# A change to a kernel

A Trainium2 kernel in raw Bass. Each change is traced through the code before it is run; then its result is given, and at the end why.

## The inputs

The reference program's inputs, by name, type and shape:

~~~text
x: float32 [4, 512, 512]
fside_BxS2xS2_0: float32 [4, 512, 512]
ctx_1024: float32 [4, 512, 256]
L0_attn_q_weight: float32 [512, 512]
L0_attn_k_weight: float32 [512, 512]
L0_attn_v_weight: float32 [512, 512]
L0_attn_o_weight: float32 [512, 512]
L0_attn_q_bias: float32 [512]
L0_attn_k_bias: float32 [512]
L0_attn_v_bias: float32 [512]
L0_attn_o_bias: float32 [512]
L0_ffn_router_w: float32 [8, 512]
L0_ffn_w1: float32 [2048, 512]
L0_ffn_b1: float32 [2048]
L0_ffn_w2: float32 [512, 2048]
L0_ffn_b2: float32 [512]
~~~

## The kernel

This version passes the check below. Parts that the changes do not touch are left out, as marked.

~~~python
from contextlib import ExitStack
import concourse.bass as bass
from concourse import mybir
F32, BF16, F16, U32 = mybir.dt.float32, mybir.dt.bfloat16, mybir.dt.float16, mybir.dt.uint32
ALU, ACT, AX = mybir.AluOpType, mybir.ActivationFunctionType, mybir.AxisListType
RMAX = bass.bass_isa.ReduceOp.max
P = 128
B, S, D = 4, 512, 512
T = B * S
NT = T // P
CT = D // P
HEADS, DH = 32, 16
CHUNK = 64
NC = T // CHUNK
GH = 4
NG = HEADS // GH
NI = B * NG
KB = S // P
QMAX = 7.0
ROUND = 12582912.0
TWO_ONES = 1.0 + 0x3F80 / 2.0 ** 23
LN_EPS = 1e-5
W_TOP, H_TOP = 2.0 ** 14, 2.0 ** 15
X_NORM = 23.0
HALVES = ((0, 0), (0, 1), (1, 0))
E, CAP, FF = 8, 128, 2048
SLOTS = E * CAP
ST = SLOTS // P
FT = FF // P
FFH = D // 2
EPS = 1e-6
Q8 = 127.0
RING = 4
MROW = 96
Q_PARTS = (0, 0, 0, 1, 1, 2)
K_PARTS = (0, 1, 2, 0, 1, 0)
class Own:
    def __init__(self, eng, sem):
        self.eng, self.sem, self.n = eng, sem, 0
    def __call__(self, ins):
        self.n += 1
        ins.then_inc(self.sem, 1)
        self.eng.wait_ge(self.sem, self.n)
def decoder_kernel(nc, x, fside, ctxw, wq, wk, wv, wo, bq, bk, bv, bo, router, w1, b1, w2, b2, out):
    ctx = ExitStack()
    with ctx:
        def sb(name, shape, dt=F32):
            return ctx.enter_context(nc.sbuf_tensor(name, shape, dt))
        def sem(name):
            return ctx.enter_context(nc.semaphore(name))
        def dram(name, shape, dt=F32):
            return nc.dram_tensor(name, shape, dt, kind="Internal").ap()
        slab = [sb(f"slab{i}", [P, 8192]) for i in range(5)]
        X = slab[0][:, :].rearrange("p (t d) -> p t d", d=D)
        HT = slab[1][:, :].rearrange("p (b c t) -> p b c t", b=B, c=CT)
        QT = slab[2][:, 0:4096].bitcast(BF16).rearrange("p (b c t) -> p b c t", b=B, c=CT)
        QTF = slab[2][:, 0:4096].bitcast(BF16)
        XF = [slab[2][:, 4096:6144], slab[2][:, 6144:8192], slab[1][:, 6144:8192]]
        SPLIT = slab[1][:, 0:6144].bitcast(BF16).rearrange("p (r s t) -> p r s t", r=2, s=3)
        WT3 = slab[3][:, 0:6144].rearrange("p (m i o) -> p m i o", m=3, i=CT)
        WR = slab[4][:, 0:4096].rearrange("p (r o d) -> p r o d", r=2, o=CT)
        WI = slab[4][:, 4096:6144].bitcast(BF16).rearrange("p (r o d) -> p r o d", r=2, o=CT)
        WTMP = slab[4][:, 6144:8192].rearrange("p (o d) -> p o d", o=CT)
        V = slab[4][:, :].rearrange("p (b g k c) -> p b g k c", b=B, g=NG, k=KB)
        CBB = slab[3][:, :].rearrange("p (t d) -> p t d", d=D)
        QP = slab[2][:, 0:4096].bitcast(BF16).rearrange("p (r h q) -> p r h q", r=RING, h=GH)
        KP = slab[2][:, 4096:8192].bitcast(BF16).rearrange("p (r h q) -> p r h q", r=RING, h=GH)
        PROB = slab[3][:, :].rearrange("p (k h q) -> p k h q", k=KB, h=GH)
        CTX = slab[1][:, :].rearrange("p (g q) -> p g q", q=S)
        H2 = slab[1][:, :].rearrange("p (t d) -> p t d", d=D)
        DIN = (D, FFH)
        def tiles(n, lo, width, dt=F32):
            a = slab[n][:, lo:lo + (width * 4 if dt == F32 else width * 2)]
            a = a if dt == F32 else a.bitcast(dt)
            return a.rearrange("p (t d) -> p t d", t=4)
        def turned(n, lo, w):
            return slab[n][:, lo:lo + w * 2].bitcast(BF16).rearrange("p (i t) -> p i t", i=w // P)
        LSTEPS = 2 * B
        def chain(n):
            return n % 2
        def layer(n):
            return (n // 2) % 2
        def batch(n):
            return 2 * (n % 2) + n // 4
        def width(n):
            return DIN[layer(n)]
        OWN_SLAB = (2, 4)
        LW = [[tiles(3, 4096 * c + 2048 * a, DIN[a]) for a in range(2)] for c in range(2)]
        LA = [tiles(3, 4096 * c + 3072, FFH) for c in range(2)]
        LXQ = [[tiles(m, 0, w, BF16) for w in DIN] for m in OWN_SLAB]
        LWQ = [[tiles(m, 1024, w, BF16) for w in DIN] for m in OWN_SLAB]
        LXT = [[turned(m, 2048, w) for w in DIN] for m in OWN_SLAB]
        LWT = [[turned(m, 3072, w) for w in DIN] for m in OWN_SLAB]
        LXM = [slab[m][:, 2048:2560] for m in OWN_SLAB]
        LH = [tiles(m, 4096, D) for m in OWN_SLAB]
        DIAG = [slab[m][:, 6144:7680].rearrange("p (a d) -> p a d", a=3) for m in OWN_SLAB]
        ROWW = [slab[m][:, 7680:8192] for m in OWN_SLAB]
        def xin(n):
            return H2[:, 4 * batch(n):4 * batch(n) + 4] if layer(n) == 0 else LA[chain(n)]
        WRAW1 = slab[2][:, :].rearrange("p (j d) -> p j d", d=D)
        WRAW2 = slab[1][:, :].rearrange("p (o f) -> p o f", o=CT)
        def halves(ap, n):
            return ap.bitcast(F16).rearrange("p (s n f) -> p s n f", s=2, n=n)
        W1T, W2T = halves(slab[3][:, :], CT), halves(slab[4][:, :], FT)
        XG = slab[2][:, 0:4096].rearrange("p (t d) -> p t d", d=D)
        XGT = halves(slab[2][:, 4096:8192], CT)
        HID = [halves(slab[n][:, :], FT) for n in range(2)]
        SPREAD = slab[4][:, 0:DH * P]
        DENS, RECIP = slab[4][:, 2048:2560], slab[4][:, 2560:3072]
        EARLY = NI - RING
        ROWS_A = (B - 1) * NG * GH
        WB = sb("WB", [P, 4, CT, D], BF16)
        WOT = sb("WOT", [P, CT, D])
        HB = sb("HB", [P, 4, D])
        SWV, SWO = sb("SWV", [P, D]), sb("SWO", [P, D])
        identf, ones = sb("identf", [P, P]), sb("ones", [P, P])
        identb = sb("identb", [P, P], BF16)
        LWM = [HB[:, 0], HB[:, 1]]
        CXS = HB[:, 0:2]
        VST = HB[:, 2:4].rearrange("p r (k h c) -> p r k h c", k=KB, h=GH)
# ... lines 121 to 129 left out
        AQ, BQ = sb("AQ", [P, 2, CT, NC]), sb("BQ", [P, 2, CT, NC])
        NM = SWV[:, 144:144 + 16 * RING].rearrange("p (r n) -> p r n", r=RING)
        MS = SWV[:, 128:144].bitcast(BF16)
        MT = SWV[0:32, 0:128].bitcast(BF16).rearrange("p (a q) -> p a q", a=2)
# ... lines 134 to 141 left out
        def route(*shape, dt=F32):
            n = 1
            for d in shape:
                n *= d
            words = n if dt != BF16 else n // 2
            a = wbf[:, at[0]:at[0] + words]
            at[0] += words
            if dt != F32:
                a = a.bitcast(dt)
            names = "abcd"[:len(shape)]
            return a.rearrange(f"p ({' '.join(names)}) -> p {' '.join(names)}",
                               **{k: v for k, v in zip(names[1:], shape[1:])}) if len(shape) > 1 else a
        tri, onesb = route(P, dt=BF16), route(P, dt=BF16)
        RWT = route(CT, 32)
        LG, PR = route(NT, E), route(NT, E)
        mxl = route(NT)
        TOP, IDX = route(NT, E), route(NT, E, dt=U32)
        idxf = route(2, NT)
        iota8 = route(E, dt=F32)
        OH = route(2 * NT, E)
        OHB = route(2 * NT, E, dt=BF16)
        CUMA, CUMB, TOT = route(2 * NT, E), route(2 * NT, E), route(2 * NT, E)
# ... lines 164 to 168 left out
        META = route(NT, 4)
        SMETA = route(ST, 4)
        sid = route(ST, dt=U32)
        RWRAW = route(D)
        LGT = route(S)
        assert at[0] <= 4096
        b1col = sb("b1col", [P, FT])
        fsum = small["cmax"][:, 0:3]
        ftop = small["cmax"][:, 3:6]
        froot = small["cmax"][:, 6:8]
        fbound = small["cmax"][:, 8:10]
        fw = small["cmax"][:, 10:12]
        fback1, fhid, fback2 = (small["cmax"][:, n:n + 1] for n in (12, 13, 14))
        WBANK = (0, 1, 6, 7)
        b2row = WOT[:, 0]
        YR = WOT[:, 1:3]
        PS = ctx.enter_context(nc.psum_tensor("PS", [P, 8, 512], F32))
        WTRB = PS[:, 4:6, :].rearrange("p a b -> p (a b)").bitcast(BF16).rearrange("p (i o) -> p i o", i=CT)
        QKS = [dram(f"{n}_split", [3, NI, GH * DH, S], BF16) for n in "qk"]
        CVD = [dram(f"chunk_bias_rows{n}", [NC, D]) for n in range(2)]
        METAD = dram("slot_tokens", [SLOTS, 4])
        CBT = small["mn"][:, :].rearrange("p (c n) -> p c n", c=CT)
        DEN = dram("denominators", [NI * GH, S])
        BCN = B * CT * (S // CHUNK)
        def bc(ap):
            return ap.unsqueeze(2).broadcast_to([P, ap.shape[1], CHUNK])
        def by_chain(ap):
            return ap.rearrange("p (a b t) -> p a b t", a=2, b=2)
        def by_chunk(ap):
            return ap.rearrange("p (n k) -> p n k", k=CHUNK)
        def over_channels(ap):
            return ap[:, :].rearrange("p (b c n) -> p c b n", b=B, c=CT)
        Q_DVE, Q_ACT = 100, 28
        def quantised(lo, hi):
            a = slab[1][:, CHUNK * lo:CHUNK * hi]
            return a, by_chunk(a)
# ... lines 205 to 207 left out
        dve_own, pool_own = sem("dve_own"), sem("pool_own")
# ... lines 209 to 238 left out
        l_wmax, l_mm, l_h, l_silu, l_diagw = sem("l_wmax"), sem("l_mm"), sem("l_h"), sem("l_silu"), sem("l_diagw")
        x2_done, x2_out, w1_in, w2_in, b12_in, rw_in, meta_init = (
            sem(n) for n in ("x2_done", "x2_out", "w1_in", "w2_in", "b12_in", "rw_in", "meta_init"))
        lgt_ready, logit_tr, wt_tr, wt_out, rwt_ready, logit_mm, lg_ready, lg_exp = (
            sem(n) for n in ("lgt_ready", "logit_tr", "wt_tr", "wt_out", "rwt_ready", "logit_mm", "lg_ready", "lg_exp"))
        oh_ready, cum_ready, any_ready, rank_ready, dest_ready, meta_out, meta_in = (
            sem(n) for n in ("oh_ready", "cum_ready", "any_ready", "rank_ready", "dest_ready", "meta_out", "meta_in"))
        sid_ready, xg_zero = sem("sid_ready"), sem("xg_zero")
        xg_in = [sem(f"xg_in{t}") for t in range(ST)]
        sq_ready, b1_ready, f_top, f_scales, wt_lo, x_lo, gelu_done, hid_lo = (
            sem(n) for n in ("sq_ready", "b1_ready", "f_top", "f_scales", "wt_lo", "x_lo", "gelu_done", "hid_lo"))
        f1_mm, gelu_out, f2_mm, y_ready, y_out = (sem(n) for n in ("f1_mm", "gelu_out", "f2_mm", "y_ready", "y_out"))
        def steps(eng, body):
            for i in range(RING):
                body(i, i)
            with eng.Fori(1, NI // RING - 1) as n:
                for r in range(RING):
                    body(n * RING + r, r)
            for i in range(NI - RING, NI):
                body(i, i % RING)
        ORDER = [(0, 0), (1, 0), (0, 1), (1, 1), (2, 0), (2, 1), (3, 0), (3, 1)]
        DONE = {k: ORDER.index((k, 1)) for k in range(KB)}
        FIRST, TURNED = 12, 8
        TURN = [("S", 1 + (n + FIRST) // 16, (n + FIRST) % 16) for n in range(16)]
        TURN.insert(TURNED, ("M", 1, 0))
        LEAD = [(2 * s + (2 * s >= TURNED), 2 * s + 2 + (2 * s + 2 >= TURNED)) for s in range(8)]
        SBANK = (0, 1, 7)
        def previous(n):
            n -= {0: 2, 1: 2, 2: 5}.get(n, 3)
            return n % len(TURN), n // len(TURN)
        NORM_BANKS = 3 * SBANK + (2, 3, 4, 5) + SBANK
        SPREADS = {1: 1, 2: 1, 3: 1, 5: 1, 6: 1, 7: 1}
        def norm_banks(k):
            return 4 if k < 3 else 2
        def v_bank(t):
            return 4 * (1 - t // 2 % 2) + t % 2
        def exists(j):
            return not isinstance(j, int) or 0 <= j < NI
        def turns(i, lo=0, hi=len(TURN)):
            for n in range(lo, hi):
                kind, ahead, m = TURN[n]
                if exists(i + ahead):
                    yield kind, i + ahead, m, n
        def wait(eng, semaphore, value):
            if not isinstance(value, int) or value > 0:
                eng.wait_ge(semaphore, value)
# ... lines 285 to 288 left out
            def load_w(m):
                if m >= 2:
                    sp.dma_start(WR[:, m % 2], weights[m].rearrange("(o p) d -> p o d", p=P)).then_inc(w_in[m], 16)
                    return
                for g in range(2):
                    for h in range(GH):
                        sp.dma_start(WR[64 * g + h:64 * g + 64:GH, m % 2],
                                     weights[m].rearrange("(o g h j) d -> g h j o d", g=2, h=GH, j=DH)[g, h]
                                     ).then_inc(w_in[m], 16)
            def load_x(b):
                sp.dma_start(X[:, 4 * b:4 * b + 4], x[b].rearrange("(t p) d -> p t d", p=P)).then_inc(x_in[b], 16)
# ... lines 300 to 317 left out
            def load_qk(i, r):
                row = 0
                for count in (3, 2, 1):
                    for m, dst in enumerate((QP, KP)):
                        part = Q_PARTS[row // DH]
                        src = QKS[m][part:part + 1] if m == 0 else QKS[m][0:count]
                        src = src[:, bass.ds(i, 1)].rearrange("s a (j h) q -> j (s a) (h q)", h=GH)
                        if m == 0:
                            src = src.broadcast_to([DH, count, GH * S])
                        sp.dma_start(dst[row:row + DH * count, r].rearrange("p h q -> p (h q)"),
                                     src).then_inc(qk_in[r], 16)
                    row += DH * count
# ... lines 330 to 342 left out
            def send_maxima(j, r):
                wait(sp, mt_copied, j + 1)
                sp.dma_start(QP[MROW:MROW + 2, r % RING].rearrange("a h (t q) -> a (h t) q", t=4),
                             MT[:, r % 2]).then_inc(mrow_in[r % 2], 16)
            def send_context(i, r):
                sp.wait_ge(cx_copied, i + 1)
                g = (i - r % 2) // 2 if isinstance(i, int) else (i - r % 2) * S
                for h in range(GH):
                    p0 = 64 * (r % 2) + DH * h
                    dst = CTX[p0:p0 + DH, g] if isinstance(i, int) else slab[1][p0:p0 + DH, bass.ds((i - r % 2) * (S // 2), S)]
                    sp.dma_start(dst, CXS[32 * h:32 * h + DH, r % 2]).then_inc(cx_out[r % 2], 16)
                sp.dma_start(DEN[bass.ds(i * GH, GH)], CXS[DH:P:32, r % 2]).then_inc(cx_out[r % 2], 16)
            def body(i, r):
                if exists(i + 3):
                    wait(sp, st_ready, 8 * i)
                    load_qk(i + 3, (r + 3) % RING)
                if exists(i + 1):
                    send_maxima(i + 1, r + 1)
                if not (isinstance(i, int) and i == 0):
                    send_context(i - 1, (r - 1) % RING)
                if isinstance(i, int) and i == EARLY:
                    sp.dma_start(DENS[0:ROWS_A], DEN[0:ROWS_A]).then_inc(den_in[0], 16)
# ... lines 365 to 399 left out
        def _(pool):
# ... lines 401 to 407 left out
            nc.gpsimd.memset(rnd[:, 1:2], -ROUND).then_inc(consts, 1)
            def inv_std(lo, hi, k):
                pool.wait_ge(ve_ready, k)
                r, v, h = (by_chain(a[:, :])[:, :, lo:hi] for a in (rstd, ve, half))
                nc.gpsimd.tensor_tensor(r, v, h, ALU.pow).then_inc(rstd_ready, 1)
            def quantise(k):
                pool.wait_ge(tm_ready, k)
                nc.gpsimd.partition_all_reduce(tmaxb[:, :], tm[:, :], P, RMAX).then_inc(tmax_ready, 1)
            inv_std(0, 2, 1)
            for k, v in enumerate((bq, bk)):
                for g in range(2):
                    for h in range(GH):
                        pool.dma_start(bcol[64 * g + h:64 * g + 64:GH, k],
                                       v.rearrange("(o g h j) -> g h j o", g=2, h=GH, j=DH)[g, h],
                                       allow_slow_non_contiguous=True).then_inc(bcol_in, 16)
            quantise(1)
            def third(k):
                pool.wait_ge(qk_m, k + 1)
                nc.gpsimd.tensor_tensor(SPLIT[:, k % 2, 2], XF[k % 3], SPLIT[:, k % 2, 1],
                                        ALU.subtract).then_inc(qk_l, 1)
            pool.wait_ge(cbb_in, 32)
            for t in range(NT):
                if t % 2 == 0 and t:
                    third(t // 2 - 1)
                pool.wait_ge(v_scaled, t + 1)
                nc.gpsimd.tensor_tensor(V[:, t // KB, :, t % KB], HB[:, t % 4].rearrange("p (g c) -> p g c", g=NG),
                                        CBB[:, t].rearrange("p (g c) -> p g c", g=NG), ALU.add).then_inc(v_added, 1)
            third(7)
            pool.wait_ge(v_added, NT)
            own(nc.gpsimd.memset(VST[:, :, :, :, DH:32], 1.0))
            def body(i, r):
                wait(pool, pv_done, KB * (i - 1))
                src = slab[4][:, bass.ds(i * (KB * 64), KB * 64)].rearrange("p (k h j) -> p k h j", k=KB, h=GH)
                for k in range(KB):
                    ins = nc.gpsimd.tensor_copy(VST[:, r % 2, k, :, 0:DH], src[:, k])
                ins.then_inc(vst_ready, 1)
                if isinstance(i, int) and i in (EARLY, EARLY + 1):
                    n = 64 * (i - EARLY)
                    nc.gpsimd.tensor_copy(SPREAD.rearrange("p (r j) -> p r j", j=DH)[:, n:n + 64],
                                          identf[:, n:n + 64].unsqueeze(2).broadcast_to([P, 64, DH])).then_inc(consts, 1)
            steps(pool, body)
            quantise(2)
            pool.wait_ge(cbb_in, 64)
            for t in range(NT):
                pool.wait_ge(o_scaled, t + 1)
                nc.gpsimd.tensor_tensor(HB[:, t % 4], HB[:, t % 4], CBB[:, t], ALU.add).then_inc(o_added, 1)
            inv_std(0, 1, 2)
            own(nc.gpsimd.memset(ls[:, :], 0.5))
            def root(n):
                w = width(n) // P
                pool.wait_ge(l_ratio, n + 1)
                nc.gpsimd.tensor_tensor(lsi[:, 0:w], lr[:, 0:w], ls[:, 0:w], ALU.pow).then_inc(l_root, 1)
            def weight_diagonal(n):
                c = chain(n)
                pool.wait_ge(l_scale, n + 1)
                nc.gpsimd.tensor_tensor(DIAG[c][:, 2].rearrange("p (o q) -> p o q", q=P),
                                        identf[:, :].unsqueeze(1).broadcast_to([P, CT, P]),
                                        lsc[c][:, 1].unsqueeze(2).broadcast_to([P, CT, P]), ALU.mult).then_inc(l_diagw, 1)
# ... lines 466 to 475 left out
                                        pattern=[[1, P]], channel_multiplier=-1))
            own(nc.gpsimd.memset(onesb[:, :], 1.0))
            own(nc.gpsimd.iota(sid, pattern=[[0, ST]], base=T, channel_multiplier=0))
            own(nc.gpsimd.tensor_copy(SMETA[:, :, 0], sid))
            nc.gpsimd.memset(SMETA[:, :, 1:4], 0.0).then_inc(sid_ready, 1)
            own(nc.gpsimd.iota(dest, pattern=[[P, NT]], base=0, channel_multiplier=1))
            own(nc.gpsimd.tensor_copy(META[:, :, 0], dest))
            own(nc.gpsimd.iota(dest[:, 0:E], pattern=[[1, E]], base=0, channel_multiplier=0))
            nc.gpsimd.tensor_copy(iota8, dest[:, 0:E]).then_inc(sid_ready, 1)
            def largest(k, lo, hi):
                own(nc.gpsimd.partition_all_reduce(ftop[:, lo:hi], fsum[:, lo:hi], P, RMAX))
                own(nc.gpsimd.tensor_scalar(froot[:, k:k + 1], ftop[:, lo:lo + 1], 1e-30, None, ALU.max))
                nc.gpsimd.tensor_tensor(froot[:, k:k + 1], froot[:, k:k + 1], half[:, 0:1], ALU.pow).then_inc(f_top, 1)
            pool.wait_ge(sq_ready, 1)
            pool.wait_ge(b1_ready, 1)
            largest(0, 0, 2)
            pool.wait_ge(dest_ready, 1)
            pool.wait_ge(meta_init, 16)
            for t in range(NT):
                nc.gpsimd.indirect_dma_start(METAD, bass.IndirectOffsetOnAxis(dest[:, t:t + 1], 0), META[:, t], None,
                                             bounds_check=SLOTS - 1, oob_is_err=False).then_inc(meta_out, 16)
                if t == NT // 2:
                    pool.wait_ge(sq_ready, 2)
                    largest(1, 2, 3)
            pool.wait_ge(wt_tr, 16)
            nc.gpsimd.memset(XG, 0.0).then_inc(xg_zero, 1)
            pool.wait_ge(xg_zero, 1)
            pool.wait_ge(sid_ready, 3)
            pool.wait_ge(x2_out, 16 * B)
            rows = out.rearrange("b s d -> (b s) d")
            for t in range(ST):
                nc.gpsimd.indirect_dma_start(XG[:, t], None, rows, bass.IndirectOffsetOnAxis(sid[:, t:t + 1], 0),
                                             bounds_check=T - 1, oob_is_err=False).then_inc(xg_in[t], 16)
            for t in range(ST):
                pool.wait_ge(y_ready, t + 1)
                nc.gpsimd.indirect_dma_start(rows, bass.IndirectOffsetOnAxis(sid[:, t:t + 1], 0), XG[:, t], None,
                                             bounds_check=T - 1, oob_is_err=False).then_inc(y_out, 16)
        @block.vector
        def _(dve):
# ... lines 515 to 517 left out
            def weight(m):
                dve.wait_ge(w_in[m], 16 if m >= 2 else 128)
                own(nc.vector.tensor_reduce(wamax[:, :], WR[:, m % 2], AX.X, ALU.max, apply_absolute_value=True))
                own(nc.vector.tensor_scalar(sw[:, m], wamax[:, :], 1.0 / QMAX, 1e-9, ALU.mult, ALU.max))
                nc.vector.reciprocal(swi[:, m], sw[:, m]).then_inc(sw_ready, 1)
            def statistics(lo, hi):
                for t in range(lo, hi):
                    ins = nc.vector.bn_stats(stats[:, t], X[:, t])
                own(ins)
            def moments(lo, hi):
                for t in range(NT):
                    if lo <= t // KB % 2 < hi:
                        ins = nc.vector.bn_aggr(mv[:, t], stats[:, t])
                own(ins)
                nc.vector.tensor_scalar(by_chain(ve[:, :])[:, :, lo:hi], by_chain(mv[:, :, 1])[:, :, lo:hi], LN_EPS, None,
                                        ALU.add).then_inc(ve_ready, 1)
            def norm(k):
                if k == 1:
                    for b in range(B):
                        dve.wait_ge(x_in[b], 16)
                        statistics(KB * b, KB * b + KB)
                    moments(0, 2)
                dve.wait_ge(rstd_ready, (1, 5)[k - 1])
                for t in range(NT):
                    if t >= 4:
                        dve.wait_ge(rows_tr, NT * (k - 1) + t - 3)
                    nc.vector.tensor_scalar(HB[:, t % 4], X[:, t], mv[:, t, 0:1], rstd[:, t:t + 1],
                                            ALU.subtract, ALU.mult).then_inc(rows_ready, 1)
            def extremes(b):
                lo, hi = b * BCN // B, (b + 1) * BCN // B
                _, v = quantised(lo, hi)
                nc.vector.tensor_reduce(small["mx"][:, lo:hi], v, AX.X, ALU.max)
                own(nc.vector.tensor_reduce(small["mn"][:, lo:hi], v, AX.X, ALU.min))
            def quantise(k):
# ... lines 552 to 558 left out
                nc.vector.tensor_reduce(tm[:, :].rearrange("p (b n) -> p b n", b=B),
                                        s["cmax"][:, :].rearrange("p (b c n) -> p b n c", b=B, c=CT), AX.X,
                                        ALU.max).then_inc(tm_ready, 1)
                nc.vector.tensor_copy(flat["mn"].rearrange("p (c b n) -> p c b n", b=B, c=CT),
                                      over_channels(s["cbias"])).then_inc(cbt_ready, 1)
                own(nc.vector.memset(flat["pw"], 2.0 ** -7))
                dve.wait_ge(tmax_ready, k)
                def each_tile(ap):
                    return ap[:, :].rearrange("p (b n) -> p b n", b=B).unsqueeze(2).broadcast_to([P, B, CT, NC // B])
                def four(ap):
                    return ap[:, :].rearrange("p (b c n) -> p b c n", b=B, c=CT)
                own(nc.vector.tensor_copy(four(s["mx"]), each_tile(tmaxb)))
                def passes(j, dst):
                    return nc.vector.scalar_tensor_tensor(flat[dst], flat["cmax"], 2.0 ** (7 - j), flat["mx"],
                                                          ALU.mult, ALU.is_gt)
# ... lines 574 to 633 left out
            def rest(k):
                dve.wait_ge(qk_h, k + 1)
                nc.vector.tensor_tensor(XF[k % 3], XF[k % 3], SPLIT[:, k % 2, 0], ALU.subtract).then_inc(qk_r, 1)
            def v_rows(t):
                dve.wait_ge(v_mm, t + 1)
                if t >= 4:
                    dve.wait_ge(v_added, t - 3)
                nc.vector.scalar_tensor_tensor(HB[:, t % 4], PS[:, v_bank(t)], s0col[:, t:t + 1], SWV[:, :],
                                               ALU.mult, ALU.mult).then_inc(v_scaled, 1)
# ... lines 643 to 695 left out
            def residual(t):
                dve.wait_ge(o_added, t + 1)
                nc.vector.tensor_tensor(X[:, t], X[:, t], HB[:, t % 4], ALU.add).then_inc(x1_done, 1)
# ... lines 699 to 712 left out
            def second_norm(n):
                dve.wait_ge(rstd_ready, 2 + n // 4)
                for t in range(4 * batch(n), 4 * batch(n) + 4):
                    ins = nc.vector.tensor_scalar(H2[:, t], X[:, t], mv[:, t, 0:1], rstd[:, t:t + 1], ALU.subtract,
                                                  ALU.mult)
                own(ins)
            def weight_maxima(n):
                dve.wait_ge(lw_in[n % 4], 16 * (n // 4 + 1))
                nc.vector.tensor_reduce(LWM[chain(n)][:, 0:width(n)],
                                        LW[chain(n)][layer(n)].rearrange("p t d -> p d t"), AX.X, ALU.max,
                                        apply_absolute_value=True).then_inc(l_wmax, 1)
# ... lines 724 to 763 left out
            def steps_of_rounding(n):
                c, xi, wi = chain(n), xin(n), LW[chain(n)][layer(n)]
                dve.wait_ge(l_xs, n + 1)
                nc.vector.tensor_reduce(lmax[:, 0], xi, AX.X, ALU.max, apply_absolute_value=True)
                own(nc.vector.tensor_reduce(lmax[:, 1], wi, AX.X, ALU.max, apply_absolute_value=True))
                own(nc.vector.tensor_scalar(lsc[c], lmax, EPS, 1.0 / Q8, ALU.max, ALU.mult))
                nc.vector.reciprocal(lin[c], lsc[c]).then_inc(l_scale, 1)
                dve.wait_ge(l_scale, n + 1)
                for t in range(4):
                    ins = nc.vector.tensor_scalar(xi[:, t], xi[:, t], lin[c][:, 0, t:t + 1], ROUND, ALU.mult, ALU.add)
                own(ins)
                nc.vector.tensor_scalar(LXQ[c][layer(n)], xi, ROUND, None, ALU.subtract).then_inc(l_xq, 1)
            def product(n):
                c = chain(n)
                dve.wait_ge(l_out, 3 * n + 3)
                for t in range(4):
                    dve.wait_ge(l_mm, 4 * n + t + 1)
                    nc.vector.scalar_tensor_tensor(LH[c][:, t], PS[:, 4 * c + (2, 3, 0, 1)[t]], lsc[c][:, 0, t:t + 1],
                                                   ROWW[c], ALU.mult, ALU.mult).then_inc(l_h, 1)
            def finish(n):
                c = chain(n)
                if layer(n) == 0:
                    dve.wait_ge(l_silu, 2 * (n // 4) + c + 1)
                    own(nc.vector.tensor_tensor(LA[c], LH[c][:, :, 0:FFH], LH[c][:, :, FFH:D], ALU.mult))
                else:
                    b = batch(n)
                    dve.wait_ge(l_h, 4 * n + 4)
                    nc.vector.tensor_tensor(X[:, 4 * b:4 * b + 4], X[:, 4 * b:4 * b + 4], LH[c], ALU.add
                                            ).then_inc(x2_done, 1)
                    dve.wait_ge(x2_done, 2 * (n // 4) + c + 1)
                    statistics(4 * b, 4 * b + 4)
# ... lines 795 to 807 left out
            dve.wait_ge(b12_in, 32)
            nc.vector.tensor_reduce(fsum[:, 1:2], b1col[:, :], AX.X, ALU.max, apply_absolute_value=True).then_inc(b1_ready, 1)
            own(nc.vector.memset(RWT, 0.0))
            dve.wait_ge(rwt_ready, 1)
# ... lines 812 to 817 left out
            own(nc.vector.tensor_reduce(mxl, LG, AX.X, ALU.max))
            nc.vector.tensor_tensor(LG, LG, mxl.unsqueeze(2).broadcast_to([P, NT, E]), ALU.subtract).then_inc(lg_ready, 1)
            dve.wait_ge(lg_exp, 1)
            own(nc.vector.tensor_reduce(mxl, PR, AX.X, ALU.add))
            own(nc.vector.reciprocal(wgt, mxl))
# ... lines 823 to 834 left out
            nc.vector.tensor_copy(OHB, OH).then_inc(oh_ready, 1)
            def prefix(total, a, b, count):
                src, step = total, 1
                while step < count:
                    dst = a if src is not a else b
                    own(nc.vector.tensor_copy(dst[:, 0:step], src[:, 0:step]))
                    own(nc.vector.tensor_tensor(dst[:, step:count], src[:, step:count], src[:, 0:count - step], ALU.add))
                    src, step = dst, 2 * step
                return src
            dve.wait_ge(f_top, 1)
            own(nc.vector.tensor_scalar(fw[:, 0:1], froot[:, 0:1], W_TOP, None, ALU.mult))
            own(nc.vector.reciprocal(fbound[:, 0:1], froot[:, 0:1]))
            own(nc.vector.tensor_scalar(fback1, fbound[:, 0:1], 1.0 / W_TOP, None, ALU.mult))
            own(nc.vector.scalar_tensor_tensor(fbound[:, 1:2], fbound[:, 0:1], X_NORM, ftop[:, 1:2], ALU.mult, ALU.add))
            own(nc.vector.reciprocal(fhid, fbound[:, 1:2]))
            nc.vector.tensor_scalar(fhid, fhid, H_TOP, None, ALU.mult).then_inc(f_scales, 1)
            dve.wait_ge(cum_ready, 2)
            own(nc.vector.tensor_copy(TOT, PS[:, 3, 0:2 * NT * E].rearrange("p (t e) -> p t e", e=E)))
            at_end = prefix(TOT, CUMA, CUMB, 2 * NT)
            own(nc.vector.tensor_tensor(TOT, at_end, TOT, ALU.subtract))
            own(nc.vector.tensor_tensor(CUMB, PS[:, 2, 0:2 * NT * E].rearrange("p (t e) -> p t e", e=E), TOT, ALU.add))
            own(nc.vector.tensor_tensor(CUMA, CUMB, OH, ALU.mult))
            own(nc.vector.tensor_reduce(cnt, CUMA, AX.X, ALU.add))
            own(nc.vector.tensor_scalar(keep, cnt, float(CAP), None, ALU.is_le))
            own(nc.vector.tensor_tensor(anyk, keep[:, 0:NT], keep[:, NT:2 * NT], ALU.max))
            nc.vector.tensor_copy(anyb, anyk).then_inc(any_ready, 1)
            own(nc.vector.tensor_tensor(cnt[:, 0:NT], keep[:, 0:NT], TOP[:, :, 0], ALU.mult))
            own(nc.vector.tensor_tensor(cnt[:, NT:2 * NT], keep[:, NT:2 * NT], TOP[:, :, 1], ALU.mult))
# ... lines 863 to 870 left out
            own(nc.vector.scalar_tensor_tensor(mxl, mxl, -1.0 - 2 * SLOTS, anyk, ALU.add, ALU.mult))
            nc.vector.tensor_scalar(dest, mxl, float(2 * SLOTS), None, ALU.add).then_inc(dest_ready, 1)
            def low(n):
                part = W1T[:, :, :, P * n:P * n + P] if n < FT else W2T[:, :, n - FT]
                ps = PS[:, WBANK[n % 4]]
                ps = ps.rearrange("p (c q) -> p c q", c=CT) if n < FT else ps
                dve.wait_ge(wt_out, n + 1)
                nc.vector.scalar_tensor_tensor(part[:, 1], ps, fw[:, n // FT:n // FT + 1], part[:, 0], ALU.mult,
                                               ALU.subtract).then_inc(wt_lo, 1)
            dve.wait_ge(f_scales, 1)
            for n in range(FT):
                low(n)
            dve.wait_ge(f_top, 2)
            own(nc.vector.tensor_scalar(fw[:, 1:2], froot[:, 1:2], W_TOP, None, ALU.mult))
            own(nc.vector.reciprocal(fback2, froot[:, 1:2]))
            nc.vector.scalar_tensor_tensor(fback2, fback2, 1.0 / (W_TOP * H_TOP), fbound[:, 1:2], ALU.mult,
                                           ALU.mult).then_inc(f_scales, 1)
            for n in range(FT, 2 * FT):
                if n == 2 * FT - 3:
                    dve.wait_ge(meta_in, 16)
                    nc.vector.tensor_copy(sid, SMETA[:, :, 0]).then_inc(sid_ready, 1)
                low(n)
            dve.wait_ge(f_scales, 2)
            def low_rows(t):
                dve.wait_ge(rows_out, 2 * NT + t + 1)
                nc.vector.tensor_tensor(XGT[:, 1, :, P * t:P * t + P], PS[:, 6 + t % 2].rearrange("p (c q) -> p c q", c=CT),
                                        XGT[:, 0, :, P * t:P * t + P], ALU.subtract).then_inc(x_lo, 1)
            for t in range(ST):
                dve.wait_ge(xg_in[t], 16)
# ... lines 900 to 905 left out
            for n in range(2 * FT):
                h, j = n // FT, n % FT
                dve.wait_ge(gelu_out, n + 1)
                nc.vector.scalar_tensor_tensor(HID[h][:, 1, j], HB[:, n % 4], fhid, HID[h][:, 0, j], ALU.mult,
                                               ALU.subtract).then_inc(hid_lo, 1)
            for t in range(ST):
                dve.wait_ge(f2_mm, t + 1)
                own(nc.vector.scalar_tensor_tensor(YR[:, t % 2], PS[:, 4 + t % 2], fback2, b2row, ALU.mult, ALU.add))
                nc.vector.scalar_tensor_tensor(XG[:, t], YR[:, t % 2], SMETA[:, t, 1:2], XG[:, t], ALU.mult,
                                               ALU.add).then_inc(y_ready, 1)
        @block.tensor
        def _(pe):
            pe.wait_ge(consts, 2)
            pe.wait_ge(dve_own, 1)
            def weight(m):
                pe.wait_ge(wi_ready, m + 1)
                pe.wait_ge(wb_out, m)
                for o in range(CT):
                    for i in range(CT):
                        ins = nc.tensor.transpose(WTRB[:, i, P * o:P * o + P], WI[:, m % 2, o, P * i:P * i + P], identb[:, :])
                ins.then_inc(wb_tr, 1)
                pe.wait_ge(wo_out, m)
                for o in range(CT):
                    for i in range(CT):
                        ins = nc.tensor.transpose(PS[:, i, P * o:P * o + P], WR[:, m % 2, o, P * i:P * i + P], identf[:, :])
                ins.then_inc(wo_tr, 1)
            def norm(k, count=NT, first=0):
                for t in range(first, count):
                    n = NT * (k - 1) + t
                    pe.wait_ge(rows_ready, n + 1)
                    banks = norm_banks(k)
                    if t >= banks:
                        pe.wait_ge(rows_out, n - banks + 1)
                        if k == 3:
                            pe.wait_ge(x_lo, t - 1)
                    for c in range(CT):
                        ins = nc.tensor.transpose(PS[:, 8 - banks + t % banks, P * c:P * c + P], HB[:, t % 4, P * c:P * c + P], identf[:, :])
                    ins.then_inc(rows_tr, 1)
# ... lines 944 to 953 left out
            for n in range(2):
                nc.tensor.matmul(PS[:, 3 + n, :], ones[:, :], HB[:, 2 * n], start=True, stop=True).then_inc(swrow_ready, 1)
            pe.wait_ge(cbt_ready, 1)
            for m in range(2):
# ... lines 958 to 1006 left out
            def context(i, r, k):
                pe.wait_ge(probs, 8 * i + DONE[k] + 1)
                if k == 0:
                    pe.wait_ge(vst_ready, i + 1)
                    wait(pe, cx_copied, i)
                for h in range(GH):
                    ins = nc.tensor.matmul(PS[32 * h:32 * h + 32, 6, :], VST[:, r % 2, k, h, :], PROB[:, k, h, :],
                                           start=k == 0, stop=k == KB - 1)
                ins.then_inc(pv_done, 1)
# ... lines 1016 to 1075 left out
            def turn_maxima(n):
                c = chain(n)
                if n < 2:
                    pe.wait_ge(cbrow_ready, 2)
                else:
                    pe.wait_ge(l_h, 4 * (n - 1))
                for a, m, ready in ((1, LWM[c], l_wmax), (0, LXM[c], l_max)):
                    pe.wait_ge(ready, n + 1)
                    for i in range(width(n) // P):
                        ins = nc.tensor.transpose(PS[:, 4 * c + a, P * i:P * i + P], m[:, P * i:P * i + P], identf[:, :])
                ins.then_inc(l_maxt, 1)
            def spread_roots(n):
                c, w = chain(n), width(n)
                pe.wait_ge(l_diag, n + 1)
                for a in range(2):
                    nc.tensor.matmul(PS[:, 4 * c + 2 + a, 0:w], ones[:, :], DIAG[c][:, a, 0:w], start=True,
                                     stop=True).then_inc(l_row, 1)
            def turn(n, k):
                c = chain(n)
                ps = PS[:, 4 * c + 2 * (1 - k):4 * c + 2 * (1 - k) + 2].rearrange("p a b -> p (a b)").bitcast(BF16)
                pe.wait_ge((l_xq, l_wq)[k], n + 1)
                if k:
                    pe.wait_ge(l_out, 3 * n + 1)
                for i in range(width(n) // P):
                    for t in range(4):
                        ins = nc.tensor.transpose(ps[:, S * i + P * t:S * i + P * t + P],
                                                  (LXQ, LWQ)[k][c][layer(n)][:, t, P * i:P * i + P], identb[:, :])
                ins.then_inc(l_qt, 1)
            turn_maxima(0)
            spread_roots(0)
            for n in range(LSTEPS):
                c, ic, more = chain(n), width(n) // P, n + 1 < LSTEPS
                pe.wait_ge(l_diagw, n + 1)
                nc.tensor.matmul(PS[:, 4 * c, :], ones[:, :], DIAG[c][:, 2], start=True, stop=True).then_inc(l_rowt, 1)
                if more:
                    turn_maxima(n + 1)
# ... lines 1112 to 1136 left out
                ins = nc.tensor.transpose(PS[:, 0, P * q:P * q + P], LGT[:, P * q:P * q + P], identf[:, :])
            ins.then_inc(logit_tr, 1)
            pe.wait_ge(oh_ready, 1)
            for a, m in enumerate((tri, onesb)):
                nc.tensor.matmul(PS[:, 2 + a, 0:2 * NT * E], m[:, :], OHB.rearrange("p t e -> p (t e)"), start=True,
                                 stop=True).then_inc(cum_ready, 1)
            pe.wait_ge(any_ready, 1)
            for a, m in enumerate((tri, onesb)):
                nc.tensor.matmul(PS[:, 4 + a, 0:NT], m[:, :], anyb, start=True, stop=True).then_inc(rank_ready, 1)
            for n in range(2 * FT):
                if n % FT == 0:
                    pe.wait_ge((w1_in, w2_in)[n // FT], 16)
                if n >= 4:
                    pe.wait_ge(wt_lo, n - 3)
                for i in range(CT):
                    raw = WRAW1[:, n, P * i:P * i + P] if n < FT else WRAW2[:, i, P * (n - FT):P * (n - FT) + P]
                    ins = nc.tensor.transpose(PS[:, WBANK[n % 4], P * i:P * i + P], raw, identf[:, :])
                ins.then_inc(wt_tr, 1)
            pe.wait_ge(wt_lo, 2 * FT)
            norm(3, ST // 2)
            pe.wait_ge(x_lo, ST // 2)
            for n in range(2 * FT):
                h, j = n // FT, n % FT
                if n == 3:
                    norm(3, ST, ST // 2)
                if n == FT:
                    pe.wait_ge(x_lo, ST)
                if n >= 4:
                    pe.wait_ge(gelu_done, n - 3)
                for i in range(CT):
                    for a, b in HALVES:
# ... lines 1168 to 1170 left out
            for k in range(ST):
                h, t = k // 4, k % 4
                pe.wait_ge(hid_lo, FT * (h + 1))
                if k >= 2:
                    pe.wait_ge(y_ready, k - 1)
# ... lines 1176 to 1181 left out
        def _(act):
            def weight(m):
                act.wait_ge(wb_tr, m + 1)
                nc.scalar.activation(WB[:, m], WTRB, ACT.Copy).then_inc(wb_out, 1)
                act.wait_ge(wo_tr, m + 1)
                nc.scalar.activation(WT3[:, m] if m < 3 else WOT[:, :, :], PS[:, 0:4, :], ACT.Copy).then_inc(wo_out, 1)
            def norm(k, dst=HT, count=NT):
                for t in range(count):
                    n = NT * (k - 1) + t
                    act.wait_ge(rows_tr, n + 1)
                    nc.scalar.activation(HT[:, t // 4, :, P * (t % 4):P * (t % 4) + P] if dst is HT
                                         else dst[:, 0, :, P * t:P * t + P], PS[:, 8 - norm_banks(k) + t % norm_banks(k)].rearrange(
                                             "p (c q) -> p c q", c=CT), ACT.Copy).then_inc(rows_out, 1)
            def round_weight(m):
                act.wait_ge(sw_ready, m + 1)
                if m:
                    act.wait_ge(wi_ready, m)
                for o in range(CT):
                    nc.scalar.activation(WTMP[:, o], WR[:, m % 2, o], ACT.Identity, bias=rnd[:, 0:1],
                                         scale=swi[:, m, o:o + 1]).then_inc(w_scaled, 1)
                act.wait_ge(w_scaled, CT * (m + 1))
                if m >= 2:
                    act.wait_ge(wb_tr, m - 1)
                nc.scalar.activation(WI[:, m % 2], WTMP[:, :, :], ACT.Identity, bias=rnd[:, 1:2]).then_inc(wi_ready, 1)
# ... lines 1206 to 1236 left out
            def second(k):
                act.wait_ge(qk_r, k + 1)
                nc.scalar.activation(SPLIT[:, k % 2, 1], XF[k % 3], ACT.Copy).then_inc(qk_m, 1)
# ... lines 1240 to 1249 left out
            def copy_context(i, r):
                act.wait_ge(pv_done, KB * i + KB)
                wait(act, cx_out[r % 2], 40 * (i - r % 2))
                nc.scalar.activation(CXS[:, r % 2], PS[:, 6, :], ACT.Copy).then_inc(cx_copied, 1)
            def body(i, r):
                for s, (k, pair) in enumerate(ORDER):
                    act.wait_ge(st_ready, 8 * i + s + 1)
                    if pair == 0:
                        wait(act, pv_done, KB * (i - 1) + k + 1)
                    nc.scalar.activation(PROB[:, k, 2 * pair:2 * pair + 2], PS[:, 2 + 2 * (s % 2):4 + 2 * (s % 2), :],
                                         ACT.Exp).then_inc(probs, 1)
                    if s == 2 and not (isinstance(i, int) and i == 0):
                        copy_context(i - 1, (r - 1) % RING)
# ... lines 1263 to 1265 left out
            def silu(n):
                act.wait_ge(l_h, 4 * n + 4)
                gate = LH[chain(n)][:, :, 0:FFH]
                nc.scalar.activation(gate, gate, ACT.Silu).then_inc(l_silu, 1)
# ... lines 1270 to 1280 left out
                nc.scalar.activation(ROWW[c], PS[:, 4 * c], ACT.Copy).then_inc(l_out, 1)
                for k, dst in enumerate((LXT, LWT)):
                    ps = PS[:, 4 * c + 2 * (1 - k):4 * c + 2 * (1 - k) + 2].rearrange("p a b -> p (a b)").bitcast(BF16)
                    act.wait_ge(l_qt, 2 * n + k + 1)
                    nc.scalar.activation(dst[c][a], ps[:, 0:4 * width(n)].rearrange("p (i t) -> p i t", t=S),
                                         ACT.Copy).then_inc(l_out, 1)
            norm(2)
            act.wait_ge(l_h, 8 * B)
            act.wait_ge(x2_done, B)
            act.wait_ge(w1_in, 16)
            nc.scalar.activation(slab[3][:, :], slab[2][:, :], ACT.Square, accum_out=fsum[:, 0:1]).then_inc(sq_ready, 1)
            act.wait_ge(lg_ready, 1)
            nc.scalar.activation(PR, LG, ACT.Exp).then_inc(lg_exp, 1)
            act.wait_ge(w2_in, 16)
            nc.scalar.activation(slab[4][:, :], slab[1][:, :], ACT.Square, accum_out=fsum[:, 2:3]).then_inc(sq_ready, 1)
            act.wait_ge(sq_ready, 2)
            for n in range(2 * FT):
                if n % FT == 0:
                    act.wait_ge(f_scales, n // FT + 1)
                act.wait_ge(wt_tr, n + 1)
                ps = PS[:, WBANK[n % 4]]
                if n < FT:
                    dst, ps = W1T[:, 0, :, P * n:P * n + P], ps.rearrange("p (c q) -> p c q", c=CT)
                else:
                    dst = W2T[:, 0, n - FT]
                nc.scalar.activation(dst, ps, ACT.Copy, scale=fw[:, n // FT:n // FT + 1]).then_inc(wt_out, 1)
            norm(3, XGT, ST)
            act.wait_ge(b12_in, 32)
            act.wait_ge(x2_out, 16 * B)
            for n in range(2 * FT):
                h, j = n // FT, n % FT
                act.wait_ge(f1_mm, n + 1)
                if n >= 4:
                    act.wait_ge(hid_lo, n - 3)
                nc.scalar.activation(HB[:, n % 4], PS[:, n % 4], ACT.Gelu, bias=b1col[:, j:j + 1],
                                     scale=fback1).then_inc(gelu_done, 1)
                act.wait_ge(gelu_done, n + 1)
                nc.scalar.activation(HID[h][:, 0, j], HB[:, n % 4], ACT.Copy, scale=fhid).then_inc(gelu_out, 1)
_INS = ["x", "fside_BxS2xS2_0", "ctx_1024", "L0_attn_q_weight", "L0_attn_k_weight", "L0_attn_v_weight",
        "L0_attn_o_weight", "L0_attn_q_bias", "L0_attn_k_bias", "L0_attn_v_bias", "L0_attn_o_bias",
        "L0_ffn_router_w", "L0_ffn_w1", "L0_ffn_b1", "L0_ffn_w2", "L0_ffn_b2"]
def kernel(**inputs):
# ... lines 1323 to 1328 left out
    for name in _INS:
        a = _np.ascontiguousarray(inputs[name])
        arrays[f"in_{name}"] = a
        args.append(nc.dram_tensor(f"in_{name}", a.shape, _mybir.dt.from_np(a.dtype), kind="ExternalInput").ap())
    args.append(nc.dram_tensor("out_dram", (4, 512, 512), _mybir.dt.float32, kind="ExternalOutput").ap())
# ... lines 1334 to 1337 left out
~~~

## The check

Each version is built for the chip and then run in the instruction-level simulator with its race detector on. The run must end, and the outputs must be finite and agree with the reference within bounds. A version can fail by a data race, a semaphore race, a deadlock, NaN or inf, wrong values, a read of memory that it has not written, or a refusal by the build. The simulator fills memory that was never written with NaN and refuses most reads of bytes that still belong to an earlier tile.

## Change 1, to the kernel above

~~~diff
--- before.py
+++ after.py
@@ -245,8 +245,8 @@
             sem(n) for n in ("oh_ready", "cum_ready", "any_ready", "rank_ready", "dest_ready", "meta_out", "meta_in"))
         sid_ready, xg_zero = sem("sid_ready"), sem("xg_zero")
         xg_in = [sem(f"xg_in{t}") for t in range(ST)]
-        sq_ready, b1_ready, f_top, f_scales, wt_lo, x_lo, gelu_done, hid_lo = (
-            sem(n) for n in ("sq_ready", "b1_ready", "f_top", "f_scales", "wt_lo", "x_lo", "gelu_done", "hid_lo"))
+        sq_ready, b1_ready, f_mm, f_sum, f_top, f_scales, wt_lo, x_lo, gelu_done, hid_lo = (
+            sem(n) for n in ("sq_ready", "b1_ready", "f_mm", "f_sum", "f_top", "f_scales", "wt_lo", "x_lo", "gelu_done", "hid_lo"))
         f1_mm, gelu_out, f2_mm, y_ready, y_out = (sem(n) for n in ("f1_mm", "gelu_out", "f2_mm", "y_ready", "y_out"))
         def steps(eng, body):
             for i in range(RING):
@@ -482,23 +482,16 @@
             own(nc.gpsimd.tensor_copy(META[:, :, 0], dest))
             own(nc.gpsimd.iota(dest[:, 0:E], pattern=[[1, E]], base=0, channel_multiplier=0))
             nc.gpsimd.tensor_copy(iota8, dest[:, 0:E]).then_inc(sid_ready, 1)
-            def largest(k, lo, hi):
-                own(nc.gpsimd.partition_all_reduce(ftop[:, lo:hi], fsum[:, lo:hi], P, RMAX))
-                own(nc.gpsimd.tensor_scalar(froot[:, k:k + 1], ftop[:, lo:lo + 1], 1e-30, None, ALU.max))
+            def root_of_norm(k):
+                pool.wait_ge(f_sum, k + 1)
                 nc.gpsimd.tensor_tensor(froot[:, k:k + 1], froot[:, k:k + 1], half[:, 0:1], ALU.pow).then_inc(f_top, 1)
-            pool.wait_ge(sq_ready, 1)
-            pool.wait_ge(b1_ready, 1)
-            largest(0, 0, 2)
             pool.wait_ge(dest_ready, 1)
             pool.wait_ge(meta_init, 16)
             for t in range(NT):
                 nc.gpsimd.indirect_dma_start(METAD, bass.IndirectOffsetOnAxis(dest[:, t:t + 1], 0), META[:, t], None,
                                              bounds_check=SLOTS - 1, oob_is_err=False).then_inc(meta_out, 16)
-                if t == NT // 2:
-                    pool.wait_ge(sq_ready, 2)
-                    largest(1, 2, 3)
-            pool.wait_ge(wt_tr, 16)
-            nc.gpsimd.memset(XG, 0.0).then_inc(xg_zero, 1)
+                if t in (0, 4):
+                    root_of_norm(t // 4)
             pool.wait_ge(xg_zero, 1)
             pool.wait_ge(sid_ready, 3)
             pool.wait_ge(x2_out, 16 * B)
@@ -841,13 +834,6 @@
                     own(nc.vector.tensor_tensor(dst[:, step:count], src[:, step:count], src[:, 0:count - step], ALU.add))
                     src, step = dst, 2 * step
                 return src
-            dve.wait_ge(f_top, 1)
-            own(nc.vector.tensor_scalar(fw[:, 0:1], froot[:, 0:1], W_TOP, None, ALU.mult))
-            own(nc.vector.reciprocal(fbound[:, 0:1], froot[:, 0:1]))
-            own(nc.vector.tensor_scalar(fback1, fbound[:, 0:1], 1.0 / W_TOP, None, ALU.mult))
-            own(nc.vector.scalar_tensor_tensor(fbound[:, 1:2], fbound[:, 0:1], X_NORM, ftop[:, 1:2], ALU.mult, ALU.add))
-            own(nc.vector.reciprocal(fhid, fbound[:, 1:2]))
-            nc.vector.tensor_scalar(fhid, fhid, H_TOP, None, ALU.mult).then_inc(f_scales, 1)
             dve.wait_ge(cum_ready, 2)
             own(nc.vector.tensor_copy(TOT, PS[:, 3, 0:2 * NT * E].rearrange("p (t e) -> p t e", e=E)))
             at_end = prefix(TOT, CUMA, CUMB, 2 * NT)
@@ -877,9 +863,23 @@
                 dve.wait_ge(wt_out, n + 1)
                 nc.vector.scalar_tensor_tensor(part[:, 1], ps, fw[:, n // FT:n // FT + 1], part[:, 0], ALU.mult,
                                                ALU.subtract).then_inc(wt_lo, 1)
+            dve.wait_ge(f_mm, 1)
+            own(nc.vector.tensor_copy(ftop[:, 0:2], PS[:, 3, 256:258]))
+            nc.vector.tensor_scalar(froot[:, 0:1], ftop[:, 0:1], 1e-30, None, ALU.max).then_inc(f_sum, 1)
+            dve.wait_ge(f_top, 1)
+            own(nc.vector.tensor_scalar(fw[:, 0:1], froot[:, 0:1], W_TOP, None, ALU.mult))
+            own(nc.vector.reciprocal(fbound[:, 0:1], froot[:, 0:1]))
+            own(nc.vector.tensor_scalar(fback1, fbound[:, 0:1], 1.0 / W_TOP, None, ALU.mult))
+            own(nc.vector.scalar_tensor_tensor(fbound[:, 1:2], fbound[:, 0:1], X_NORM, ftop[:, 1:2], ALU.mult, ALU.add))
+            own(nc.vector.reciprocal(fhid, fbound[:, 1:2]))
+            nc.vector.tensor_scalar(fhid, fhid, H_TOP, None, ALU.mult).then_inc(f_scales, 1)
+            dve.wait_ge(f_mm, 2)
+            nc.vector.tensor_scalar(froot[:, 1:2], PS[:, 3, 258:259], 1e-30, None, ALU.max).then_inc(f_sum, 1)
             dve.wait_ge(f_scales, 1)
             for n in range(FT):
                 low(n)
+            dve.wait_ge(wt_tr, FT)
+            nc.vector.memset(XG, 0.0).then_inc(xg_zero, 1)
             dve.wait_ge(f_top, 2)
             own(nc.vector.tensor_scalar(fw[:, 1:2], froot[:, 1:2], W_TOP, None, ALU.mult))
             own(nc.vector.reciprocal(fback2, froot[:, 1:2]))
@@ -1143,6 +1143,11 @@
             pe.wait_ge(any_ready, 1)
             for a, m in enumerate((tri, onesb)):
                 nc.tensor.matmul(PS[:, 4 + a, 0:NT], m[:, :], anyb, start=True, stop=True).then_inc(rank_ready, 1)
+            pe.wait_ge(b1_ready, 1)
+            pe.wait_ge(any_ready, 1)
+            for k, (lo, hi) in enumerate(((0, 2), (2, 3))):
+                pe.wait_ge(sq_ready, k + 1)
+                nc.tensor.matmul(PS[:, 3, 256 + lo:256 + hi], ones[:, :], fsum[:, lo:hi], start=True, stop=True).then_inc(f_mm, 1)
             for n in range(2 * FT):
                 if n % FT == 0:
                     pe.wait_ge((w1_in, w2_in)[n // FT], 16)
@@ -1287,10 +1292,10 @@
             norm(2)
             act.wait_ge(l_h, 8 * B)
             act.wait_ge(x2_done, B)
+            act.wait_ge(lg_ready, 1)
+            nc.scalar.activation(PR, LG, ACT.Exp).then_inc(lg_exp, 1)
             act.wait_ge(w1_in, 16)
             nc.scalar.activation(slab[3][:, :], slab[2][:, :], ACT.Square, accum_out=fsum[:, 0:1]).then_inc(sq_ready, 1)
-            act.wait_ge(lg_ready, 1)
-            nc.scalar.activation(PR, LG, ACT.Exp).then_inc(lg_exp, 1)
             act.wait_ge(w2_in, 16)
             nc.scalar.activation(slab[4][:, :], slab[1][:, :], ACT.Square, accum_out=fsum[:, 2:3]).then_inc(sq_ready, 1)
             act.wait_ge(sq_ready, 2)
~~~

### Trace

1. Hunks in order.
 - Semaphores `f_mm` and `f_sum` are added.
 - Pool: `largest` (two all-reduces and a clamp into `ftop`, `froot`) becomes `root_of_norm`, called at t = 0 and 4. The XG memset leaves Pool.
 - DVE: the `fw`/`fbound`/`fhid` block moves from before `cum_ready` to after `dest_ready`.
 - DVE also gains reads of `PS[:, 3, 256:258]` and `PS[:, 3, 258:259]`, and `memset(XG, 0.0)` after `wt_tr >= FT`.
 - PE: two matmuls of `ones` with `fsum` into bank 3, columns 256:258 and 258:259, each incrementing `f_mm`.
 - ACT: the Exp of `LG` moves ahead of the first Square.

2. Values. Does a sum replace a maximum safely? `ftop[0]` was the largest per-partition sum of squares and is now the sum over 128 partitions. `froot` is a power of it, and `fback1` and `fback2` are derived from the same `froot` and `fbound`, so the scales cancel. The norm grows by at most sqrt(128), about 11.3, so `W_TOP` = 16384 loses under four binary digits of fp16 range in a high/low split. The sum of per-partition |b1| maxima is still an upper bound in `fbound`. The numbers remain bounds, finite and above 1e-30.

3. Operands. `ones` is fp32 [128,128], `fsum[:, 0:2]` is fp32 [128,2], and the output is fp32 in PSUM. DVE reads PSUM with one tensor input each time. Pool touches only `froot` and `half` in SBUF. All are legal.

4. Who writes `fsum` before PE reads it? Column 0 is ACT's accumulator, closed by `sq_ready >= 1`. Column 1 is DVE's reduce, closed by `pe.wait_ge(b1_ready, 1)`. Column 2 is ACT's second accumulator, closed by `sq_ready >= 2`; matmul 1 does not read column 2.

5. Deadlock on the first scales.
 - ACT: `lg_ready`, Exp, `w1_in`, Square 1, `w2_in`, Square 2.
 - DVE: `lg_ready`, waits `lg_exp`, reaches `oh_ready`, `cum_ready` 2, `any_ready`, the ranks, `dest_ready`, then `f_mm` 1.
 - PE: `oh_ready`, `any_ready`, rank matmuls, then `sq_ready` 1 gives `f_mm` 1. None of that waits on `f_top`.
 - DVE posts `f_sum` 1. Pool passes `dest_ready` and `meta_init`, issues t = 0, and posts `f_top` 1. DVE posts `f_scales` 1. No cycle appears.

6. Second scales. PE needs `sq_ready` 2, which ACT reaches before its wait on `f_scales`. DVE sees `f_mm` 2 and posts `f_sum` 2, and Pool at t = 4 posts `f_top` 2. Low(0..15) needs `wt_out`, which needs `f_scales` 1 and `wt_tr`. After the memset DVE waits `f_top` 2, independent of later DVE work. Pool's remaining scatters feed `meta_in`, wanted only at n = 29. The SP lines that load w2 are left out; the old ACT also needed `w2_in` before its first `wt_out`.

7. In-place `froot`. DVE writes column 0, increments `f_sum`, and Pool powers it after `f_sum >= 1`. DVE reads after `f_top >= 1`. Column 1 follows the same path with 2. `ftop[:, 0:2]` is written under `own`, so the clamp and the later `fbound` read are both waited for.

8. XG. `XG` is `slab[2][:, 0:4096]`, the lower half of `WRAW1`. Its last readers are transposes n = 0..15, closed by `dve.wait_ge(wt_tr, FT)` with FT = 16. The ACT Square of slab 2 precedes `sq_ready` 1, `f_mm` 1 and so the memset. Pool gathers after `xg_zero >= 1`.

9. Exp before Square. PR and LG are route storage, the Square touches slabs 2 and 3. `own` counters compute their own targets, so removed and added calls renumber themselves; PE's printed wait on `dve_own` is for 1 only.

10. Bank 3 at matmul 1. The onesb matmul wrote columns 0:256 (2*16*8), and DVE copied them into `TOT` under `own` before `any_ready`. PE waits `any_ready >= 1`, so matmul 1 does not meet that read. Bank 2's read closes the same way.

11. Bank 3 at matmul 2. What keeps it from the DVE copy `own(nc.vector.tensor_copy(ftop[:, 0:2], PS[:, 3, 256:258]))`? That copy starts on `f_mm >= 1`, before matmul 2 is required to have run. Matmul 2 waits only `sq_ready >= 2`, an ACT increment coming from `w2_in` and a Square of slab 1. ACT's path to it contains no wait on `f_sum`, `f_top` or the copy. So PE may write bank 3 columns 258:259 while DVE reads columns 256:258 on all four quadrants.
 The bytes are disjoint. However, the Trainium skill's page on PSUM says that a TensorE write and a VectorE read in one bank and quadrant collide even at disjoint columns, and that ordering must be by bank and quadrant. The data of matmul 1 survives matmul 2's `start=True`, which clears bits only; the access conflict is what stays open.

12. How near are they in time? Square 1 and Square 2 over 8192 elements take about 7 us each, so `sq_ready` 2 comes roughly 14 us after `lg_exp`. DVE in that span runs some forty small waited operations and reaches the copy at a similar order of time. Overlap is possible but not assured; the lack of an edge holds on every schedule.

13. Other bank 3 users. `wt_tr` uses banks 0, 1, 6, 7. The f1 matmuls into `PS[:, n % 4]` come after `wt_lo >= 32`, which follows both new DVE reads in program order. The second read is after `f_mm >= 2`. These close.

14. Weighing. Values, legality, waits and the XG move hold. The open place is the pair in bank 3: matmul 2 against the `ftop` copy. If the detector judges PSUM by bank and by ordering, a race is expected there; if by bytes or by actual overlap, the version would probably run through. The forecast is a PSUM bank race, with real doubt.

Verdict before the run: it fails with a data race (chance of passing: 44 in 100).

### Result

The version failed with a data race.

~~~text
PsumBankConflict: PSUM bank conflict (core 0): PE WRITE(PS) and the earlier DVE READ(PS) both use PSUM bank 3, partitions 0-31, and nothing orders them: the earlier instruction is DVE instruction #1252 and engine PE is only synchronized with DVE instructions through #1233.
Prior Instruction I-2824 : DVE TensorCopy wait:S[f_mm]>=1 out=[dt.float32@cmax_set+3:[[128, 128], [1, 2]]] in=[dt.float32@PS_set+1792:[[4096, 128], [1, 2]]]  update:S[dve_own]++1
Current Instruction I-5486 :  PE Matmult wait:S[sq_ready]>=2 out=[dt.float32@PS_set+1794:[[4096, 128], [1, 1]]] in=[dt.float32@cmax_set+2:[[128, 128], [1, 1]], dt.float32@ones_set:[[128, 128], [1, 128]]] start_tensor_calc=True stop_tensor_calc=True tile_size=(128, 128) tile_position=(0, 0)  update:S[f_mm]++1
~~~

## Trying a fix

Step 11 found it: DVE I-2824, #1252, reads `PS_set+1792`, bank 3 column 256; PE I-5486 writes `PS_set+1794`, column 258, knowing DVE only through #1233. Matmul 2 needs an edge from that copy; the clamp's `f_sum`, posted after `own`, supplies it.

~~~diff
--- before.py
+++ after.py
@@ -1148,4 +1148,5 @@
             for k, (lo, hi) in enumerate(((0, 2), (2, 3))):
                 pe.wait_ge(sq_ready, k + 1)
+                wait(pe, f_sum, k)
                 nc.tensor.matmul(PS[:, 3, 256 + lo:256 + hi], ones[:, :], fsum[:, lo:hi], start=True, stop=True).then_inc(f_mm, 1)
             for n in range(2 * FT):
~~~

At k = 0 the helper emits no wait; at k = 1 PE waits for `f_sum` 1, which DVE posts after its owned copy and needs only `f_mm` 1. No cycle appears. The second `f_sum` increment follows `f_mm` 2, hence PE's wait, so the count is safe. Later writers of bank 3 follow DVE's second read through `wt_lo`. What remains is a hidden fault resting on left-out SP lines or on the numeric bounds. Chance of passing: 88 in 100.

The patched version passed the check.

The pass confirms that waiting on `f_sum` 1 closes the conflict without deadlock; the patched version was not run on a chip. It cures the fault and keeps the whole change; matmul 2, and PE's transposes behind it, now wait for the copy and clamp. Another bank for matmul 2 would also do, if no other engine can be accessing that bank then. "needs only `f_mm` 1" passes over DVE's program order: DVE first waits for `cum_ready` 2 and posts `dest_ready`. PE posts `cum_ready` before `f_mm` 1, so that wait makes no cycle. The claim of no cycle rests partly on left-out DVE lines before the copy, and the claim about later bank 3 writers on left-out f1 matmul lines.

## Why change 1 failed

The deciding rule is that PSUM is ordered by bank and quadrant, not by address. It stands in the message and on the Trainium skill's PSUM page, which measured collisions at disjoint columns, with error 1004 and mostly wrong reads, so on a chip the fault can do harm if the two accesses overlap in time (not run). Before the change `largest` reduced on Pool, in SBUF, so neither PE nor DVE used bank 3 for these values.

The trace in hindsight. The forecast was right. Step 11 decided it: it names the copy, matmul 2 and the missing edge, as the message does.

Step 1 miscounts `largest`: its body holds one all-reduce and one clamp, and it was called twice. Nothing later rests on that. Step 8 gives 16 transposes as the readers of `XG`'s half; by `WRAW1[:, n]` only n = 0 to 7 read it, and the wait for 16 covers them. Recounted: 2*16*8 = 256 columns in step 10, and 8192/1.2 GHz, about 7 us, in step 12. The "some forty small waited operations" of step 12 is a guess resting partly on left-out DVE lines, and step 6 leaves the w2 load open because its SP lines are left out.

The result settles the doubt of step 14: the detector judges by bank and ordering, not by bytes. The pass of the patched version, which keeps the moved scales, the sum in place of the maximum and the XG memset, supports steps 2 and 5 to 8 in the simulator.

To carry over. Two engines' accesses to one PSUM bank and quadrant need an order between them, whatever columns they touch. When a reduction moves to matmuls that share a bank and quadrant, check that each later matmul is ordered, directly or through other waits, before or after the other engine's read of the earlier result, or give it a bank or quadrant that no other engine can be accessing then.
